# Two cross-attention layers with a channel-attention branch over eight batches

A Trainium2 kernel in raw Bass, and a series of changes to it. Each change is traced through the code, then its result is given.

The kernel runs ten slots as a software pipeline: in slot i batch i is in the layer-0 scores, batch i - 1 in the layer-0 output projection, batch i - 2 in layer 1, and batch i - 3 in its final addition. All matmul results pass through eight PSUM banks in rotation; `JOB` numbers the jobs, `use` waits for a bank's `free` count, and `full` tells the scalar or vector engine that a result is ready. Operands are split into a high and a low f32r part, so that a few matmuls together give nearly float32 products. Most softmax denominators are gathered by DMA from `u0`, `u1` and `uc`, inverted on the vector engine, stored to DRAM, and broadcast back into `rb0`, `rb1` and `rbc`. Five engine programs run side by side, and only semaphores order them against each other and against the DMAs.

## The inputs

The reference program's inputs, by name, type and shape:

~~~text
x: float32 [8, 256, 320]
ctx_768: float32 [8, 77, 192]
L0_xattn_Wq: float32 [320, 320]
L0_xattn_Wk: float32 [192, 320]
L0_xattn_Wv: float32 [192, 320]
L0_xattn_Wq_ca: float32 [4, 320]
L0_xattn_Wk_ca: float32 [192, 320]
L0_xattn_Wv_ca: float32 [192, 320]
L0_xattn_Wout: float32 [320, 320]
L0_xattn_b_out: float32 [320]
L1_xattn_Wq: float32 [320, 320]
L1_xattn_Wk: float32 [192, 320]
L1_xattn_Wv: float32 [192, 320]
L1_xattn_Wo: float32 [320, 320]
L1_xattn_bo: float32 [320]
~~~

## The kernel

This version passes the check below. Parts that the changes do not touch are left out, as marked.

~~~python
import concourse.bass as bass
from concourse import mybir
from contextlib import ExitStack
import numpy as np
B, SQ, H = 8, 256, 320
CTX, CAD, T = 77, 192, 4
QT = SQ // 128
CK = CAD // 2
HEADS0, D0, KEYS0 = 8, 40, CTX - T
HEADS1, D1, KEYS1 = 20, 16, CTX
HG0 = [3, 3, 2]
G0 = [h * D0 for h in HG0]
CCOL = HEADS0 * CAD
NC = CCOL // 128
PAIRS = HEADS0 // 2
HT = HEADS0 * T
SCALE0, SCALE1 = float(D0) ** -0.5, float(D1) ** -0.5
CA_ROW = 96
STACK = 9
WQ0C, WOC, WQ1C = H + CA_ROW - G0[2] + HT, 384, 384
KB, XK = 220, HEADS0 * (D0 + 1) + 24
HEADS_OF_TILE = [[0, 2, 4], [1, 3, 5], [6, 7]]
STRIPS1 = [(t, s) for t in range(3) for s in range(4)]
SLOTS, LAST = B + 2, B - 1
KT0 = 3 * WQ0C
def offsets(sizes):
    return [sum(sizes[:i]) for i in range(len(sizes))]
GO0, HO0 = offsets(G0), offsets(HG0)
SMALL = {"ident": 128, "head0": 3, "head8k": 24, "head8v": 24, "head96": HEADS0, "par": 2, "bias1": 3}
def job_order():
    out = []
    def jobs(batch, name, *idx):
        out.extend((name, i, batch) for i in (idx or (0,)))
# ... lines 34 to 110 left out
JOB = job_order()
# ... lines 112 to 139 left out
def xattn_kernel(nc, t):
    f32, f32r, bf16 = mybir.dt.float32, mybir.dt.float32r, mybir.dt.bfloat16
    ALU, ACT, AX = mybir.AluOpType, mybir.ActivationFunctionType, mybir.AxisListType.X
    es = ExitStack()
    with es:
        def sb(name, shape, dt=f32):
            return es.enter_context(nc.sbuf_tensor(name, shape, dt))
        def sem(name):
            return es.enter_context(nc.semaphore(name))
        def flat(buf):
            return buf if len(buf.shape) == 2 else buf[:, :, :].rearrange("p a n -> p (a n)")
        small = sb("small", [128, sum(SMALL.values())])
        o = offsets(list(SMALL.values()))
        ident, head0, head8k, head8v, head96, par, bias1 = (small[:, a:a + n] for a, n in zip(o, SMALL.values()))
        head8k, head8v = (m.rearrange("p (g h) -> p g h", g=3) for m in (head8k, head8v))
        sel = sb("sel", [128, 6, KEYS1], bf16)
        expand = sb("expand", [96, 2, SQ])
        wq0hi, wq0lo = (sb(n, [128, 3, WQ0C], f32r) for n in ("wq0hi", "wq0lo"))
        wq1hi, wq1lo = (sb(n, [128, 3, WQ1C], f32r) for n in ("wq1hi", "wq1lo"))
        wo0 = sb("wo0", [128, 2, 3, WOC], f32r)
        wo0hi, wo0lo = wo0[:, 0, :, :], wo0[:, 1, :, :]
        wo1hi, wo1lo = (sb(n, [128, 3, H], f32r) for n in ("wo1hi", "wo1lo"))
        wk2 = sb("wk2", [128, PAIRS, B * HT])
# ... lines 163 to 184 left out
        prob = sb("prob", [128, HEADS1 * SQ])
        p1 = prob[0:KEYS1, :].rearrange("p (h q) -> p h q", q=SQ)
        pc = prob[:, 0:QT * CCOL].rearrange("p (k n) -> p k n", k=QT)
        p0 = prob[0:KEYS0, QT * CCOL:QT * CCOL + HEADS0 * SQ].rearrange("p (h q) -> p h q", q=SQ)
        u0, u1, uc = sb("u0", [128, 4, SQ]), sb("u1", [128, 5, SQ]), sb("uc", [128, PAIRS, CAD])
        rb0, rb1, rbc = sb("rb0", [128, 3, SQ]), sb("rb1", [128, 3, SQ]), sb("rbc", [128, PAIRS, CAD])
        den0, den1, denc = sb("den0", [32, 64]), sb("den1", [64, 80]), sb("denc", [32, 48])
        rec0, rec1, recc = den0, den1, denc
        atu0, atu1 = sb("atu0", [128, 3, SQ]), sb("atu1", [128, 3, SQ])
        at0hi, at0lo = sb("at0hi", [128, 3, SQ], f32r), sb("at0lo", [128, 3, SQ], f32r)
        at1hi, at1lo = sb("at1hi", [128, 3, SQ], f32r), sb("at1lo", [128, 2, SQ], f32r)
        mx2, sum2, rc2 = (sb(n, [96, 2 * HEADS0]) for n in ("mx2", "sum2", "rc2"))
        sh2, e2, p2 = (sb(n, [96, 2 * HEADS0, T]) for n in ("sh2", "e2", "p2"))
        def inside(buf, at=0, n=H):
            return buf[0:CK, at:at + 2 * n].rearrange("p (j n) -> p j n", j=2)
        kp1flat = flat(kp1)
        enc = flat(u1)[0:CK, 0:2 * B * CTX].rearrange("p (j b k) -> p j b k", j=2, b=B)
        wk0, wv0, wk1 = inside(v1, 3 * PAIRS * 128), inside(flat(atu1)), inside(flat(q1), 0, WQ1C)
        ca_whole = kp1flat[0:3 * HT, 0:B * CAD]
        wkca, wvca = (inside(kp1flat, B * CAD + 2 * H * i) for i in range(2))
        wv1 = inside(flat(rb1))
        wq0t = v1[0:120, 0:3 * PAIRS * 128].rearrange("p (g n) -> p g n", g=3)
        wq0w = prob[:, 0:3 * WQ0C].rearrange("p (g n) -> p g n", g=3)
        wo0w, wq1w, wo1w = (flat(x1all)[:, a:a + n].rearrange("p (g n) -> p g n", g=3)
                            for a, n in ((0, 3 * WOC), (3 * WOC, 3 * WQ1C), (0, 3 * H)))
        kt0lo = prob[0:120, KT0:KT0 + 3 * B * KEYS0].rearrange("p (b g k) -> p b g k", g=3, b=B)
        sel_whole = flat(uc)[:, 0:6 * KEYS1]
        k2bd, v2bd = u0, atu0
# ... lines 213 to 218 left out
        bank = [es.enter_context(nc.psum_tensor(f"bank{i}", [128, 512], f32)) for i in range(8)]
        def dram(name, shape):
            return nc.dram_tensor(name, shape, f32, kind="Internal").ap()
# ... lines 222 to 231 left out
        ca_in, small_in, sel_in, expand_in = (sem(n) for n in ("ca_loaded", "small_loaded", "sel_loaded", "expand_loaded"))
        whi_ready, wlo_ready, sel_ready = sem("weights_high_ready"), sem("weights_low_ready"), sem("sel_ready")
        ca_hi, ca_split = sem("ca_high"), sem("ca_split")
        khi_ready, k2v2_masked = sem("k0_high_ready"), sem("k2_v2_masked")
        v2whi_ready = sem("v2w_high_ready")
        pool_init, dve_init, k_st, v2w_st = sem("pool_buffers_initialised"), sem("dve_buffers_initialised"), sem("k0_stored"), sem("v2w_stored")
        xt_in, xkeys_in, at0u_in, at1u_in = sem("xt_loaded"), sem("xkeys_loaded"), sem("at0_loaded"), sem("at1_loaded")
        k0s_in = [sem(f"k0s{i}_loaded") for i in range(2)]
        xhi_ready, xlo_ready, x1hi_ready, x1lo_ready = (sem(n) for n in ("xhi_ready", "xlo_ready", "x1hi_ready", "x1lo_ready"))
        kbd0_ready, cast_ready = sem("kbd0_ready"), sem("cast_ready")
        g_hi, g_copied, q0hi_ready, q0hi2_ready = sem("g_high"), sem("g_copied"), sem("q0hi_ready"), sem("q0hi2_ready")
        q_st, q0s_in, mtc_in = sem("q0_stored"), sem("q0_stack_loaded"), sem("mtc_placed")
        den0_in, den1_in, denc_in = (sem(n) for n in ("den0_gathered", "den1_gathered", "denc_gathered"))
# ... lines 245 to 257 left out
        def is_full(eng, name, i, batch):
            n = JOB[name, i, batch]
            eng.wait_ge(full[n % 8], n // 8 + 1)
        def drained(eng, name, batch, *idx):
            for i in idx:
                n = JOB[name, i, batch]
                eng.wait_ge(free[n % 8], n // 8 + 1)
        def ps_of(name, i, batch):
            return bank[JOB[name, i, batch] % 8]
        def free_of(name, i, batch):
            return free[JOB[name, i, batch] % 8]
        def full_of(name, i, batch):
            return full[JOB[name, i, batch] % 8]
        enc2_in = sem("enc_second_half_loaded")
        ones_ready = sem("ones_ready")
        block = es.enter_context(nc.Block())
        @block.sync
        def _(sp):
            def load_xt(b):
                sp.dma_start(xt[b % 2][:, :, :], t["xt"][b]).then_inc(xt_in, 16)
            def load_xkeys(b):
                sp.dma_start(flat(xkeys), t["xkeys"][b]).then_inc(xkeys_in, 16)
            def load_k0s(b):
                sp.dma_start(k0s[b % 2][0:2 * D0, :, :].bitcast(f32).rearrange("p (h g) k -> p h (g k)", g=3),
                             k_d.rearrange("(h d) v b n -> (d v) b h n", d=D0)[:, b]).then_inc(k0s_in[b % 2], 16)
                sp.dma_start(k0s[b % 2][2 * D0:3 * D0, :, :].bitcast(f32).rearrange("p (h g) k -> p h (g k)", g=3),
                             klo_d.rearrange("(h d) b n -> d b h n", d=D0)[:, b]).then_inc(k0s_in[b % 2], 16)
            def weight(dst, name, done):
                sp.dma_start(dst, t[name].rearrange("(j p) n -> p j n", p=CK)).then_inc(done, 16)
            def load_enc(half):
                n = 4 * CTX
                sp.dma_start(enc[:, :, 4 * half:4 * half + 4, :].rearrange("p j b k -> p j (b k)"),
                             t["enc"].rearrange("(j p) n -> p j n", p=CK)[:, :, n * half:n * half + n]).then_inc((enc_in, enc2_in)[half], 16)
# ... lines 291 to 296 left out
            sp.dma_start(ca_whole, t["ca"]).then_inc(ca_in, 16)
            weight(wv0, "wv0", wv0_in)
            weight(wkca, "wkca", wkca_in)
            weight(wvca, "wvca", wkca_in)
            sp.dma_start(wo0w, t["wo0"]).then_inc(wo0_in, 16)
            sp.dma_start(wq0t, t["wq0t"]).then_inc(wq0t_in, 16)
            drained(sp, "K0", 0, *range(6))
            for dst, part in ((k_d[:, 0], kt0hi[:, :, :, :].bitcast(f32)), (k_d[:, 1], kt0hi[:, :, :, :].bitcast(f32)), (klo_d, kt0lo)):
                sp.dma_start(dst.rearrange("r b n -> r (b n)"), part.rearrange("p b g k -> p (b g k)")).then_inc(k_st, 16)
            for i in range(SLOTS):
                b, c, d, e = i, i - 1, i - 2, i - 3
                s1, s2, s3, s4 = b < B, 0 <= c < B, 0 <= d < B, 0 <= e < B
                def load_rows1():
                    sp.wait_ge(u1_st, 64 * (d + 1))
                    if d:
                        sp.wait_ge(at1lo_ready, d)
                    rows = u1_d.rearrange("s j d q -> (s j d) q")
                    sp.dma_start(atu1[:, 0:2, :], rows[0:256].rearrange("(a p) q -> p a q", p=128)).then_inc(at1u_in, 16)
                    for odd in range(2):
                        sp.dma_start(atu1[64 * odd:64 * odd + 64, 2, :], rows[256:320]).then_inc(at1u_in, 16)
                def spread_reciprocals1():
                    sp.wait_ge(rec1_st, 16 * (d + 1))
                    if d:
                        sp.wait_ge(at1hi_ready, d)
                    heads = r1_d.rearrange("s (j q) -> (s j) q", q=SQ)
                    for k in range(2):
                        sp.dma_start(rb1[:, k, :], heads[8 * k:8 * k + 8].unsqueeze(1).to_broadcast([8, D1, SQ])).then_inc(rb1_in, 16)
                    for odd in range(2):
                        sp.dma_start(rb1[64 * odd:64 * odd + 64, 2, :], heads[16:20].unsqueeze(1).to_broadcast([4, D1, SQ])).then_inc(rb1_in, 16)
                def store_out(n):
                    drained(sp, *(("OUT", n, 0, 1) if n < LAST else ("OUL", n, 0, 1, 2)))
                    sp.dma_start(t["out"][n], x1[n % 3]).then_inc(out_st, 16)
                def load_v2w(n):
                    sp.dma_start(wo0[96:128, :, 2, :].bitcast(f32), v_d[n]).then_inc(v2w_in, 16)
                def store_channel_reciprocals(n):
                    sp.wait_ge(recc_ready, n + 1)
                    sp.dma_start(rc_d.rearrange("e n -> (e n)").rearrange("(p n) -> p n", p=32), recc[:, :]).then_inc(recc_st, 16)
                def spread_channel_reciprocals(n):
                    sp.wait_ge(recc_st, 16 * (n + 1))
                    for odd in range(2):
                        sp.dma_start(rbc[64 * odd:64 * odd + 48, :, :].rearrange("p a c -> p (a c)"),
                                     rc_d[odd].unsqueeze(0).to_broadcast([48, PAIRS * CAD])).then_inc(rbc_in, 16)
                if s2 and s1:
                    if c == 0:
# ... lines 341 to 357 left out
                    sp.dma_start(q0s[2 * D0:3 * D0, :, :].bitcast(f32).rearrange("p (h g) q -> p h (g q)", g=3), rows).then_inc(q0s_in, 16)
                if s1:
                    drained(sp, "M0", b, 0)
                    sp.dma_start(q0s[120:121, :, :].bitcast(f32), mt0[:, :].bitcast(f32)).then_inc(q0s_in, 16)
                    sp.dma_start(cast[96:97, :].bitcast(f32), mtc[:, :].bitcast(f32)).then_inc(mtc_in, 16)
                if i == 0:
                    load_xt(1)
                    load_xkeys(0)
                    weight(wv1, "wv1", wv1_in)
                    sp.dma_start(sel_whole, t["sel"]).then_inc(sel_in, 16)
                    weight(wk1, "wk1", wk1_in)
                    sp.dma_start(wq1w, t["wq1"]).then_inc(wq1_in, 16)
                    sp.dma_start(flat(expand), t["expand"]).then_inc(expand_in, 16)
                if s3 and d < LAST:
                    drained(sp, "PV1", d, 0, 1, 2)
                    for s in range(4):
                        sp.dma_start(u1_d[s].rearrange("j d q -> d j q"), u1[32 * s:32 * s + D1, :, :]).then_inc(u1_st, 16)
                if s1 and b:
                    load_xkeys(b)
                if s3 and d < LAST:
                    sp.wait_ge(rec1_ready, d + 1)
                    sp.dma_start(r1_d.rearrange("s n -> (s n)").rearrange("(p n) -> p n", p=64), rec1[:, :]).then_inc(rec1_st, 16)
                    if s1:
                        load_rows1()
                        spread_reciprocals1()
                    else:
                        spread_reciprocals1()
                        load_rows1()
                if s2 and b + 1 < B:
                    drained(sp, "O", c, 0, 1, 2)
                    load_xt(b + 1)
                if i == 0:
                    drained(sp, "V2W", 0, 0, 1)
                    for v, src in enumerate((v2whi.bitcast(f32), v2wlo.bitcast(f32))):
                        sp.dma_start(v_d.rearrange("(a b) r v n -> (b r) a v n", a=2)[:, :, v, :], src).then_inc(v2w_st, 16)
                    sp.wait_ge(whi_ready, 2)
                    sp.wait_ge(wlo_ready, 2)
# ... lines 395 to 401 left out
                if b + 1 < B:
                    load_k0s(b + 1)
                if s4 and b != LAST:
                    store_out(e)
                if s1:
                    sp.wait_ge(rec0_ready, b + 1)
                    sp.dma_start(r0_d.rearrange("e n -> (e n)").rearrange("(p n) -> p n", p=32), rec0[:, :]).then_inc(rec0_st, 16)
                    sp.wait_ge(u0_st, 32 * (b + 1))
                    if b:
                        sp.wait_ge(at0lo_ready, b)
                    rows = u0_d.rearrange("r (j q) -> (r j) q", q=SQ)
                    for odd in range(2):
                        sp.dma_start(atu0[0:120, odd, :], rows[192 * odd:192 * odd + 120]).then_inc(at0u_in, 16)
                    sp.dma_start(atu0[0:80, 2, :], u0b_d.rearrange("(o r) q -> r o q", o=2)[0:D0]).then_inc(at0u_in, 16)
                    if b == LAST:
                        store_channel_reciprocals(b)
                        spread_channel_reciprocals(b)
                    sp.wait_ge(rec0_st, 16 * (b + 1))
                    for odd in range(2):
                        sp.dma_start(rb0[0:120, odd, :], r0_d[odd].rearrange("(j q) -> j q", q=SQ)[0:3].unsqueeze(0).to_broadcast([D0, 3, SQ])).then_inc(rb0_in, 16)
                    sp.dma_start(rb0[0:80, 2, :], r0_d[:, 3 * SQ:4 * SQ].unsqueeze(0).to_broadcast([D0, 2, SQ])).then_inc(rb0_in, 16)
                    if b == LAST:
                        store_out(e)
# ... lines 425 to 428 left out
        def _(pe):
            mm, tr = nc.tensor.matmul, nc.tensor.transpose
            opened = [0]
            def use(name, i, batch):
                n = JOB[name, i, batch]
                assert n == opened[0], (name, i, batch)
                opened[0] += 1
                if n >= 8:
                    pe.wait_ge(free[n % 8], n // 8)
                return bank[n % 8]
            def products(out, whi, wlo, hi, lo, cols):
                for k in range(2):
                    mm(out, whi[:, k, cols], hi[:, k, :], start=k == 0, stop=False)
                    mm(out, whi[:, k, cols], lo[:, k, :], start=False, stop=False)
                    mm(out, wlo[:, k, cols], hi[:, k, :], start=False, stop=False)
                mm(out, whi[:, 2, cols], hi[:, 2, :], start=False, stop=False)
                return mm(out, wlo[:, 2, cols], hi[:, 2, :], start=False, stop=True)
# ... lines 446 to 456 left out
            def setup_k1():
                pe.wait_ge(wk1_in, 16)
                for i in range(6):
                    m, half = divmod(i, 2)
                    ps = use("K1", i, 0)
                    for j in range(2):
                        last = mm(ps[:, 0:4 * KEYS1], wk1[:, j, 128 * m:128 * m + 128], enc[:, j, 4 * half:4 * half + 4, :], start=j == 0, stop=j == 1)
                    last.then_inc(full_of("K1", i, 0), 1)
            def setup_v(name, w, keys, first, last_):
                for b in range(first, last_):
                    ps = use(name, b, 0)
                    for j in range(2):
                        last = mm(ps[0:keys, 0:H], enc[:, j, b, 0:keys], w[:, j, :], start=j == 0, stop=j == 1)
                    last.then_inc(full_of(name, b, 0), 1)
# ... lines 471 to 497 left out
            for i in range(SLOTS):
                b, c, d, f = i, i - 1, i - 2, i - 3
                s1, s2, s3, s4 = b < B, 0 <= c < B, 0 <= d < B, 0 <= f < B
                def layer1_scores(first, last_):
                    jobs = [(use("SC1", j, d), j) + STRIPS1[j] for j in range(first, last_)]
                    heads = 2 if first < 8 else 1
                    for e in range(heads):
                        for ps, j, t_, s in jobs:
                            r = slice(32 * s, 32 * s + 32)
                            mm(ps[0:KEYS1, e * SQ:(e + 1) * SQ], kp1[r, d, (2 * t_ + e) * KEYS1:(2 * t_ + e + 1) * KEYS1], q1[r, t_, :], start=True, stop=False)
                        for ps, j, t_, s in jobs:
                            last = mm(ps[0:KEYS1, e * SQ:(e + 1) * SQ], sel[32 * s:32 * s + 12, 2 * t_ + e, :], mt1[32 * s:32 * s + 12, :],
                                      start=False, stop=True)
                            if e == heads - 1:
                                last.then_inc(full_of("SC1", j, d), 1)
                def ca_maxima(first, last_):
                    for j in range(first, last_):
                        ps = use("CS", j, b)
                        for e in range(2):
                            k = (2 * j + e) * 128
                            last = mm(ps[:, e * SQ:(e + 1) * SQ], cast[0:96, k:k + 128], gst[0:96, :], start=True, stop=True)
                        last.then_inc(full_of("CS", j, b), 1)
# ... lines 520 to 529 left out
                def channel_products():
                    pe.wait_ge(hsc_ready, c + 1)
                    if c == 0:
                        drained(pe, "WK2", 0, 0, 1)
                    ps = use("S2", 0, c)
                    for half in range(2):
                        for p in range(PAIRS):
                            last = mm(ps[0:96, half * HT:(half + 1) * HT], uc[:, p, half * 96:(half + 1) * 96], wk2[:, p, c * HT:(c + 1) * HT],
                                      start=p == 0, stop=p == PAIRS - 1)
                    last.then_inc(full_of("S2", 0, c), 1)
                def expansion():
                    pe.wait_ge(p2_ready, c + 1)
                    if c == 0:
                        pe.wait_ge(expand_in, 16)
                    ps = use("EX", 0, c)
                    for half in range(2):
                        last = mm(ps[0:HT, 0:SQ], p2[:, half * HEADS0:(half + 1) * HEADS0, :].rearrange("p h t -> p (h t)"),
                                  expand[:, half, :], start=half == 0, stop=half == 1)
                    last.then_inc(full_of("EX", 0, c), 1)
                def output_projection_0():
                    if c == 0:
                        pe.wait_ge(whi_ready, 4)
                        pe.wait_ge(wlo_ready, 4)
                    pe.wait_ge(at0hi_ready, c + 1)
                    pe.wait_ge(at0lo_ready, c + 1)
                    pe.wait_ge(v2w_in, 16 * (c + 1))
                    outs = [use("O", m, c)[:, 0:SQ] for m in range(3)]
                    for m in range(3):
                        cols = slice(128 * m, 128 * m + 128)
                        for k in range(2):
                            mm(outs[m], wo0hi[0:120, k, cols], at0hi[0:120, k, :], start=k == 0, stop=False)
                            mm(outs[m], wo0hi[0:120, k, cols], at0lo[0:120, k, :], start=False, stop=False)
                            mm(outs[m], wo0lo[0:120, k, cols], at0hi[0:120, k, :], start=False, stop=False)
                    drained(pe, "EX", c, 0)
                    for m in range(3):
                        cols = slice(128 * m, 128 * m + 128)
                        mm(outs[m], wo0hi[:, 2, cols], at0hi[:, 2, :], start=False, stop=False)
                        mm(outs[m], wo0hi[:, 2, cols], at0lo[:, 2, :], start=False, stop=False)
                        mm(outs[m], wo0lo[:, 2, cols], at0hi[:, 2, :], start=False, stop=True).then_inc(full_of("O", m, c), 1)
# ... lines 569 to 577 left out
                if s1:
# ... lines 579 to 584 left out
                    ps = use("Q", 1, b)
                    products(ps[:, 0:SQ], wq0hi, wq0lo, xhi, xlo, slice(240, 368)).then_inc(full_of("Q", 1, b), 1)
                if s3:
                    pe.wait_ge(m_split, d + 1)
                    ps = use("M1", 0, d)
                    for q in range(QT):
                        last = tr(ps[:, q * 128:(q + 1) * 128], negm1[:, q, :], ident[:, :])
                    last.then_inc(full_of("M1", 0, d), 1)
                if s2 and not s1:
                    channel_products()
                if i == 0:
                    pe.wait_ge(wv0_in, 16)
                    setup_v("V0", wv0, KEYS0, 0, 3)
                    setup_ca()
                if i == 1:
                    pe.wait_ge(wv1_in, 16)
                    setup_v("V1", wv1, KEYS1, 0, 4)
                if s3:
                    drained(pe, "M1", d, 0)
                    if d == 0:
                        pe.wait_ge(sel_ready, 1)
                    layer1_scores(0, 4)
                    layer1_scores(4, 8)
                def last_values(k):
                    drained(pe, "SC1", d, *range(4 * k, 4 * k + 4))
# ... lines 610 to 736 left out
                if b == LAST:
                    pe.wait_ge(xkeys_in, 16 * (b + 1))
                    channel_values(0)
                    channel_values(1)
                if s2:
# ... lines 742 to 746 left out
                    ps = use("Q1", 1, c)
                    products(ps[:, 0:SQ], wq1hi, wq1lo, x1hi, x1lo, slice(256, 384)).then_inc(full_of("Q1", 1, c), 1)
                if b < LAST:
                    pe.wait_ge(xkeys_in, 16 * (b + 1))
                    channel_values(0)
                if s2:
# ... lines 753 to 766 left out
                    output_projection(1, d)
        @block.scalar
        def _(act):
            def copy(out, in_):
                return nc.scalar.activation(out, in_, ACT.Copy)
            def split_x(b):
                act.wait_ge(xt_in, 16 * (b + 1))
                copy(flat(xhi), flat(xt[b % 2])).then_inc(xhi_ready, 1)
            def layer1_exp(d):
                for j in range(12):
                    h, n = (2 * j, 2) if j < 8 else (8 + j, 1)
                    is_full(act, "SC1", j, d)
                    nc.scalar.activation(p1[:, h:h + n, :].rearrange("p h q -> p (h q)"), ps_of("SC1", j, d)[0:KEYS1, 0:n * SQ], ACT.Exp, scale=SCALE1)\
                        .then_inc(free_of("SC1", j, d), 1)
            split_x(0)
            act.wait_ge(wq0_in, 16)
            copy(flat(wq0hi), wq0w.rearrange("p g n -> p (g n)")).then_inc(whi_ready, 1)
            act.wait_ge(dve_init, 1)
            for i in range(6):
                half, g = divmod(i, 3)
                is_full(act, "K0", i, 0)
                copy(kt0hi[0:G0[g], 4 * half:4 * half + 4, g, :], ps_of("K0", i, 0)[0:G0[g], 0:4 * KEYS0].rearrange("p (b k) -> p b k", b=4))\
                    .then_inc(khi_ready, 1)
            for i in range(SLOTS):
                b, c, d, f = i, i - 1, i - 2, i - 3
                s1, s2, s3, s4 = b < B, 0 <= c < B, 0 <= d < B, 0 <= f < B
                if s1:
# ... lines 794 to 796 left out
                    ps = ps_of("Q", 1, b)
                    copy(gst[0:HT, :], ps[CA_ROW:CA_ROW + HT, 0:SQ]).then_inc(g_hi, 1)
                    copy(q0hi[0:G0[2], 2, :], ps[0:G0[2], 0:SQ]).then_inc(q0hi2_ready, 1)
                    act.wait_ge(g_hi, b + 1)
                    copy(gst[2 * HT:3 * HT, :], gst[0:HT, :].bitcast(f32)).then_inc(g_copied, 1)
                if i == 0:
                    act.wait_ge(wo0_in, 16)
# ... lines 804 to 821 left out
                def copy_rows():
                    act.wait_ge(at0_ready, c + 1)
                    copy(at0hi[0:120, 0:2, :], atu0[0:120, 0:2, :])
                    copy(at0hi[0:80, 2, :], atu0[0:80, 2, :]).then_inc(at0hi_ready, 1)
                def exp2():
                    drained(act, "S2", c, 0)
                    nc.scalar.activation(e2[:, :, :], sh2[:, :, :], ACT.Exp, scale=SCALE0).then_inc(e2_ready, 1)
                if s2 and not s1:
                    copy_rows()
# ... lines 831 to 835 left out
                def gather_layer1():
                    drained(act, "PV1", d, 0, 1, 2)
                    act.dma_start(den1[:, :], u1[D1:128:32, :, :]).then_inc(den1_in, 16)
                def copy_values(k):
                    n = 2 if k < 2 else 1
                    is_full(act, "PV1", k, d)
                    copy(u1[:, 2 * k:2 * k + n, :].rearrange("p a q -> p (a q)"), ps_of("PV1", k, d)[:, 0:n * SQ]).then_inc(free_of("PV1", k, d), 1)
# ... lines 843 to 869 left out
                if s1:
                    def channel_exp(k):
                        for q in range(QT):
                            j = 2 * k + q
                            is_full(act, "CT", j, b)
                            nc.scalar.activation(pc[:, q, k * 512:(k + 1) * 512], ps_of("CT", j, b)[:, :], ACT.Exp, scale=SCALE0)\
                                .then_inc(free_of("CT", j, b), 1)
                    channel_exp(0)
                    channel_exp(1)
                    if b:
                        act.wait_ge(u0_st, 32 * b)
                        act.wait_ge(den0_in, 16 * b)
                    for k in range(2):
                        is_full(act, "PV0", k, b)
                        copy(u0[:, 2 * k:2 * k + 2, :].rearrange("p a q -> p (a q)"), ps_of("PV0", k, b)[:, :]).then_inc(free_of("PV0", k, b), 1)
                    channel_exp(2)
                    drained(act, "PV0", b, 0, 1)
                    act.dma_start(den0[:, :], u0[D0:128:64, :, :]).then_inc(den0_in, 16)
                def copy_channel():
                    for j in range(2):
                        is_full(act, "CU", j, b)
                        copy(uc[:, 2 * j:2 * j + 2, :].rearrange("p a c -> p (a c)"), ps_of("CU", j, b)[:, 0:2 * CAD]).then_inc(free_of("CU", j, b), 1)
                    drained(act, "CU", b, 0, 1)
                    act.dma_start(denc[:, :], uc[D0:128:64, :, :]).then_inc(denc_in, 16)
                if b == LAST:
                    drained(act, "S2", c, 0)
# ... lines 896 to 909 left out
                if i == 0:
                    act.wait_ge(wq1_in, 16)
                    copy(flat(wq1hi), wq1w.rearrange("p g n -> p (g n)")).then_inc(whi_ready, 1)
                    act.wait_ge(wo1_in, 16)
                    copy(flat(wo1hi), wo1w.rearrange("p g n -> p (g n)")).then_inc(whi_ready, 1)
        @block.vector
        def _(dve):
            tt, cp = nc.vector.tensor_tensor, nc.vector.tensor_copy
            def reduce_max_neg(out, in_):
                return nc.vector.tensor_reduce(out=out, in_=in_, axis=AX, op=ALU.max, negate=True)
# ... lines 920 to 931 left out
            dve.wait_ge(whi_ready, 1)
            tt(flat(wq0lo), wq0w.rearrange("p g n -> p (g n)"), flat(wq0hi).bitcast(f32), ALU.subtract).then_inc(wlo_ready, 1)
            for i in range(6):
                half, g = divmod(i, 3)
                dve.wait_ge(khi_ready, i + 1)
                tt(kt0lo[0:G0[g], 4 * half:4 * half + 4, g, :], ps_of("K0", i, 0)[0:G0[g], 0:4 * KEYS0].rearrange("p (b k) -> p b k", b=4),
                   kt0hi[0:G0[g], 4 * half:4 * half + 4, g, :].bitcast(f32), ALU.subtract).then_inc(free_of("K0", i, 0), 1)
            def mask_ca(i, mask, dst):
                is_full(dve, "CA", i, 0)
                for g in range(3):
                    r = G0[g]
                    last = tt(dst[0:r, g, :].rearrange("p (b h t) -> p b h t", b=B, h=HEADS0),
                              ps_of("CA", i, 0)[0:r, g * B * T:(g + 1) * B * T].rearrange("p (b t) -> p b t", t=T).unsqueeze(2).to_broadcast([r, B, HEADS0, T]),
                              mask[0:r, g, :].unsqueeze(1).unsqueeze(3).to_broadcast([r, B, HEADS0, T]), ALU.mult)
                last.then_inc(free_of("CA", i, 0), 1)
            for i in range(SLOTS):
                b, c, d, f = i, i - 1, i - 2, i - 3
                s1, s2, s3, s4 = b < B, 0 <= c < B, 0 <= d < B, 0 <= f < B
                def ca_maxima(*idx):
                    for j in idx:
                        is_full(dve, "CS", j, b)
                        reduce_max_neg(negmc[:, 2 * j:2 * j + 2], ps_of("CS", j, b)[:, :].rearrange("p (e k) -> p e k", e=2))\
                            .then_inc(free_of("CS", j, b), 1)
                def layer1_maxima(q):
                    for s in range(4):
                        is_full(dve, "SM1", 4 * q + s, c)
                        reduce_max_neg(negm1[:, q, 32 * s:32 * s + 5], ps_of("SM1", 4 * q + s, c)[:, 0:5 * KEYS1].rearrange("p (h k) -> p h k", k=KEYS1))\
                            .then_inc(free_of("SM1", 4 * q + s, c), 1)
                def layer1_out(k, f):
                    drained(dve, "O", f, 0, 1, 2)
                    is_full(dve, "OUT", k, f)
                    for m in (0, 1) if k == 0 else (2,):
                        r = 128 if m < 2 else 64
                        last = nc.vector.scalar_tensor_tensor(out=x1[f % 3][0:r, m, :], in0=ps_of("OUT", k, f)[0:r, (m % 2) * SQ:(m % 2 + 1) * SQ],
                                                              scalar=bias1[0:r, m:m + 1], in1=x1[f % 3][0:r, m, :], op0=ALU.add, op1=ALU.add)
                    last.then_inc(free_of("OUT", k, f), 1)
                def layer0_rows():
                    dve.wait_ge(at0u_in, 48 * (c + 1))
                    dve.wait_ge(rb0_in, 48 * (c + 1))
                    tt(atu0[0:120, 0:2, :], atu0[0:120, 0:2, :], rb0[0:120, 0:2, :], ALU.mult)
                    tt(atu0[0:80, 2, :], atu0[0:80, 2, :], rb0[0:80, 2, :], ALU.mult).then_inc(at0_ready, 1)
                def channel_reciprocals(n):
                    dve.wait_ge(denc_in, 16 * (n + 1))
                    nc.vector.reciprocal(recc[:, :], denc[:, :]).then_inc(recc_ready, 1)
                def layer1_reciprocals():
                    dve.wait_ge(den1_in, 16 * (d + 1))
                    nc.vector.reciprocal(rec1[:, :], den1[:, :]).then_inc(rec1_ready, 1)
                def layer1_rows(n):
                    dve.wait_ge(at1u_in, 48 * (n + 1))
                    dve.wait_ge(rb1_in, 64 * (n + 1))
                    tt(flat(atu1), flat(atu1), flat(rb1), ALU.mult).then_inc(at1_step, 1)
                    dve.wait_ge(at1_step, n + 1)
                    cp(flat(at1hi), flat(atu1)).then_inc(at1hi_ready, 1)
                def layer0_reciprocals():
                    dve.wait_ge(den0_in, 16 * (b + 1))
                    nc.vector.reciprocal(rec0[:, :], den0[:, :]).then_inc(rec0_ready, 1)
                def copy_negated_maxima():
                    is_full(dve, "M1", 0, d)
                    cp(mt1[:, :], ps_of("M1", 0, d)[:, 0:SQ]).then_inc(free_of("M1", 0, d), 1)
                if s2 and s1:
                    channel_reciprocals(c)
                if s1:
                    dve.wait_ge(q0hi_ready, b + 1)
                    tt(q0lo[0:120, 0:2, :].rearrange("p g q -> p (g q)"), ps_of("Q", 0, b)[0:120, :],
                       q0hi[0:120, 0:2, :].bitcast(f32).rearrange("p g q -> p (g q)"), ALU.subtract).then_inc(free_of("Q", 0, b), 1)
                if s3:
                    copy_negated_maxima()
                if d == LAST:
                    layer1_rows(f)
                if s1:
# ... lines 1002 to 1004 left out
                    dve.wait_ge(q0hi2_ready, b + 1)
                    tt(q0lo[0:G0[2], 2, :], ps[0:G0[2], 0:SQ], q0hi[0:G0[2], 2, :].bitcast(f32), ALU.subtract).then_inc(free_of("Q", 1, b), 1)
                if i > 1 and s2:
                    layer0_rows()
# ... lines 1009 to 1025 left out
                        reduce_max_neg(dst, src).then_inc(free_of("SM", j, b), 1)
                if i == 1:
                    layer0_rows()
                if s2 and s1:
                    dve.wait_ge(rbc_in, 32 * (c + 1))
                    tt(flat(uc), flat(uc), flat(rbc), ALU.mult).then_inc(hsc_ready, 1)
                if s1:
                    is_full(dve, "M0", 0, b)
                    cp(mtc[:, :], ps_of("M0", 0, b)[0:NC, SQ:SQ + 128])
                    cp(mt0[:, :], ps_of("M0", 0, b)[0:STACK, 0:SQ]).then_inc(free_of("M0", 0, b), 1)
                if s2:
                    is_full(dve, "S2", 0, c)
                    s2t = ps_of("S2", 0, c)[0:96, 0:2 * HT].rearrange("p (h t) -> p h t", t=T)
                    nc.vector.reduce_max(mx2[:, :], s2t, AX).then_inc(soft2, 1)
                    dve.wait_ge(soft2, 3 * c + 1)
                    tt(sh2[:, :, :], s2t, mx2[:, :].unsqueeze(2).to_broadcast([96, 2 * HEADS0, T]), ALU.subtract).then_inc(free_of("S2", 0, c), 1)
                if d == LAST - 1:
                    layer1_out(1, f)
                    layer1_out(0, f)
                if s2:
                    dve.wait_ge(e2_ready, c + 1)
                    nc.vector.reduce_sum(sum2[:, :], e2[:, :, :], AX).then_inc(soft2, 1)
                    dve.wait_ge(soft2, 3 * c + 2)
                    nc.vector.reciprocal(rc2[:, :], sum2[:, :]).then_inc(soft2, 1)
                    dve.wait_ge(soft2, 3 * c + 3)
                    tt(p2[:, :, :], e2[:, :, :], rc2[:, :].unsqueeze(2).to_broadcast([96, 2 * HEADS0, T]), ALU.mult).then_inc(p2_ready, 1)
                if s4 and s1:
                    layer1_out(0, f)
                if i == 0:
                    for half in range(2):
                        dve.wait_ge(v2whi_ready, half + 1)
                        tt(v2wlo[:, half, :], ps_of("V2W", half, 0)[:, 0:WOC], v2whi[:, half, :].bitcast(f32), ALU.subtract)\
                            .then_inc(free_of("V2W", half, 0), 1)
                    dve.wait_ge(sel_in, 16)
                    cp(flat(sel), sel_whole).then_inc(sel_ready, 1)
                if i == 1:
                    for k in range(6):
                        m, half = divmod(k, 2)
                        is_full(dve, "K1", k, 0)
                        for e in range(2 if m < 2 else 1):
                            last = nc.vector.tensor_scalar(kp1[:, 4 * half:4 * half + 4, (2 * m + e) * KEYS1:(2 * m + e + 1) * KEYS1],
                                                           ps_of("K1", k, 0)[:, 0:4 * KEYS1].rearrange("p (b k) -> p b k", k=KEYS1),
                                                           par[:, e:e + 1], None, ALU.mult)
                        last.then_inc(free_of("K1", k, 0), 1)
                if s2:
                    is_full(dve, "EX", 0, c)
                    cp(at0hi[96:128, 2, :], ps_of("EX", 0, c)[0:HT, 0:SQ]).then_inc(ex_hi, 1)
                    dve.wait_ge(ex_hi, c + 1)
                    tt(at0lo[96:128, 2, :], ps_of("EX", 0, c)[0:HT, 0:SQ], at0hi[96:128, 2, :].bitcast(f32), ALU.subtract)\
# ... lines 1075 to 1077 left out
                if s2:
                    if c >= 3:
                        dve.wait_ge(out_st, 16 * (c - 2))
                    for m in range(3):
                        is_full(dve, "O", m, c)
                        tt(x1[c % 3][:, m, :], ps_of("O", m, c)[:, 0:SQ], xt[c % 2][:, m, :], ALU.add).then_inc(free_of("O", m, c), 1)
                    drained(dve, "O", c, 0, 1, 2)
                    cp(flat(x1hi), flat(x1[c % 3])).then_inc(x1hi_ready, 1)
                if d == LAST - 1:
                    layer1_reciprocals()
# ... lines 1088 to 1093 left out
                if d == LAST:
                    for k in range(3):
# ... lines 1096 to 1098 left out
                        is_full(dve, "PVD", k, d)
                        tt(whole[:, k, :], ps_of("PVD", k, d)[:, 0:SQ], rden[:, k, :], ALU.mult).then_inc(free_of("PVD", k, d), 1)
                if d == LAST:
                    layer1_out(0, f)
# ... lines 1103 to 1112 left out
                if s2:
                    layer1_maxima(1)
                    drained(dve, "SM1", c, *range(8))
                    strips = negm1[:, :, :].rearrange("p q (s k) -> p q s k", s=4)
                    cp(mrnd[:, :, :, :], strips[:, :, :, 0:6]).then_inc(m_rounded, 1)
                    dve.wait_ge(m_rounded, c + 1)
                    tt(strips[:, :, :, 6:12], strips[:, :, :, 0:6], mrnd[:, :, :, :], ALU.subtract).then_inc(m_split, 1)
        @block.gpsimd
        def _(pool):
# ... lines 1122 to 1124 left out
            def split_x(b):
                pool.wait_ge(xhi_ready, b + 1)
                tt(flat(xlo), flat(xt[b % 2])[:, 0:2 * SQ], flat(xhi)[:, 0:2 * SQ].bitcast(f32), ALU.subtract).then_inc(xlo_step, 1)
                pool.wait_ge(xlo_step, b + 1)
                tt(xhi[64:128, 2, :], xt[b % 2][64:128, 2, :], xhi[64:128, 2, :].bitcast(f32), ALU.subtract).then_inc(xlo_ready, 1)
                pool.wait_ge(xlo_ready, b + 1)
            def build_cast(b):
                tt(cast[0:96, :].rearrange("p (h c) -> p h c", c=CAD), ca[:, b, :].bitcast(f32).unsqueeze(1).to_broadcast([96, HEADS0, CAD]),
                   head96[0:96, :].unsqueeze(2).to_broadcast([96, HEADS0, CAD]), ALU.mult).then_inc(cast_ready, 1)
            def build_kbd0(b):
                for g in range(3):
                    r, h = G0[g], HG0[g]
                    last = tt(kbd0[0:r, KB * g:KB * g + h * KEYS0].rearrange("p (h k) -> p h k", k=KEYS0),
                              kt0hi[0:r, b, g, :].bitcast(f32).unsqueeze(1).to_broadcast([r, h, KEYS0]),
                              head0[0:r, 0:h].unsqueeze(2).to_broadcast([r, h, KEYS0]), ALU.mult)
                last.then_inc(kbd0_ready, 1)
            def split_weight(hi, lo, whole, loaded, n):
                pool.wait_ge(loaded, 16)
                pool.wait_ge(whi_ready, n)
                tt(lo, whole, hi.bitcast(f32), ALU.subtract).then_inc(wlo_ready, 1)
# ... lines 1145 to 1216 left out
_OUT = (B, 128, 3, SQ)
def kernel(**inputs):
# ... lines 1219 to 1222 left out
    def tiles(w, sizes, double):
        out = np.zeros((128, len(sizes), w.shape[1]), np.float32)
        for g, o in enumerate(offsets(sizes)):
            out[0:sizes[g], g] = w[o:o + sizes[g]]
        if double:
            out[64:128, 2] = out[0:64, 2]
        return out
# ... lines 1230 to 1266 left out
    for name, v in arrays.items():
        feed["in_" + name] = np.ascontiguousarray(v, dtype=np.float32)
        t[name] = nc.dram_tensor("in_" + name, v.shape, f32, kind="ExternalInput").ap()
    t["out"] = nc.dram_tensor("out_t", _OUT, f32, kind="ExternalOutput").ap()
# ... lines 1271 to 1275 left out
~~~

## The check

Each version is built for the chip and then run in the instruction-level simulator with its race detector on. The run must end, and the outputs must be finite and agree with the reference within bounds. A version can fail by a data race (a PSUM bank conflict among them), a semaphore race, a deadlock, NaN or inf, wrong values, a read of memory that it has not written, or a refusal by the build. The simulator fills memory that was never written with NaN and refuses most reads of bytes that still belong to an earlier tile.

## Change 1, to the kernel above

~~~diff
--- before.py
+++ after.py
@@ -188,8 +188,9 @@
         p0 = prob[0:KEYS0, QT * CCOL:QT * CCOL + HEADS0 * SQ].rearrange("p (h q) -> p h q", q=SQ)
         u0, u1, uc = sb("u0", [128, 4, SQ]), sb("u1", [128, 5, SQ]), sb("uc", [128, PAIRS, CAD])
         rb0, rb1, rbc = sb("rb0", [128, 3, SQ]), sb("rb1", [128, 3, SQ]), sb("rbc", [128, PAIRS, CAD])
-        den0, den1, denc = sb("den0", [32, 64]), sb("den1", [64, 80]), sb("denc", [32, 48])
-        rec0, rec1, recc = den0, den1, denc
+        den0, rec0 = sb("den0", [128, 16]), sb("rec0", [128, 16])
+        den1, rec1 = sb("den1", [128, 40]), sb("rec1", [128, 40])
+        denc, recc = sb("denc", [128, 12]), sb("recc", [128, 12])
         atu0, atu1 = sb("atu0", [128, 3, SQ]), sb("atu1", [128, 3, SQ])
         at0hi, at0lo = sb("at0hi", [128, 3, SQ], f32r), sb("at0lo", [128, 3, SQ], f32r)
         at1hi, at1lo = sb("at1hi", [128, 3, SQ], f32r), sb("at1lo", [128, 2, SQ], f32r)
@@ -330,7 +331,7 @@
                     sp.dma_start(wo0[96:128, :, 2, :].bitcast(f32), v_d[n]).then_inc(v2w_in, 16)
                 def store_channel_reciprocals(n):
                     sp.wait_ge(recc_ready, n + 1)
-                    sp.dma_start(rc_d.rearrange("e n -> (e n)").rearrange("(p n) -> p n", p=32), recc[:, :]).then_inc(recc_st, 16)
+                    sp.dma_start(rc_d.rearrange("e n -> (e n)").rearrange("(p n) -> p n", p=128), recc[:, :]).then_inc(recc_st, 16)
                 def spread_channel_reciprocals(n):
                     sp.wait_ge(recc_st, 16 * (n + 1))
                     for odd in range(2):
@@ -376,7 +377,7 @@
                     load_xkeys(b)
                 if s3 and d < LAST:
                     sp.wait_ge(rec1_ready, d + 1)
-                    sp.dma_start(r1_d.rearrange("s n -> (s n)").rearrange("(p n) -> p n", p=64), rec1[:, :]).then_inc(rec1_st, 16)
+                    sp.dma_start(r1_d.rearrange("s n -> (s n)").rearrange("(p n) -> p n", p=128), rec1[:, :]).then_inc(rec1_st, 16)
                     if s1:
                         load_rows1()
                         spread_reciprocals1()
~~~

The change gives den0, den1, denc and rec0, rec1, recc separate 128-partition buffers and writes the rc_d and r1_d stores with p=128. Two things are to be checked: whether the r0_d store, still written with p=32, takes the elements of rec0 in the order the rb0 loads expect, and whether each gather into den0, den1 and denc fills the elements its reciprocal reads.

`u0[D0:128:64, :, :]` names partitions 40 and 104 with 4 × 256 elements each, 2048 in all, and the new `den0` holds 128 × 16 = 2048. `reciprocal(rec0[:, :], den0[:, :])` keeps every position. The p=32 view of `r0_d` is 32 × 64 = 2048 consecutive elements. The kernel above already pairs [32, 64] with [2, 4, 256] in one DMA, so unlike shapes are walked element by element. Element k of `rec0` becomes element k of `r0_d`, and the rb0 loads read each row as `(j q)` with q = 256, the gather's own order.

The other gathers carry 4 × 5 × 256 = 5120 = 128 × 40 and 2 × 4 × 192 = 1536 = 128 × 12 elements. Each reciprocal waits for one full DMA count of 16 per batch, so it reads only gathered elements.

With the aliases, each store had to end before the next gather wrote the same bytes. The next reciprocal waits for that gather, so the separate `rec` buffers are not overwritten under a store either.

Verdict: it passes the check.

Result: the version passed the check.

## Change 2, to the kernel above

This one passes the check and is taken as given; some later changes start from it.

~~~diff
--- before.py
+++ after.py
@@ -235,7 +235,8 @@
         khi_ready, k2v2_masked = sem("k0_high_ready"), sem("k2_v2_masked")
         v2whi_ready = sem("v2w_high_ready")
         pool_init, dve_init, k_st, v2w_st = sem("pool_buffers_initialised"), sem("dve_buffers_initialised"), sem("k0_stored"), sem("v2w_stored")
-        xt_in, xkeys_in, at0u_in, at1u_in = sem("xt_loaded"), sem("xkeys_loaded"), sem("at0_loaded"), sem("at1_loaded")
+        xt_in = [sem(f"xt{i}_loaded") for i in range(2)]
+        xkeys_in, at0u_in, at1u_in = sem("xkeys_loaded"), sem("at0_loaded"), sem("at1_loaded")
         k0s_in = [sem(f"k0s{i}_loaded") for i in range(2)]
         xhi_ready, xlo_ready, x1hi_ready, x1lo_ready = (sem(n) for n in ("xhi_ready", "xlo_ready", "x1hi_ready", "x1lo_ready"))
         kbd0_ready, cast_ready = sem("kbd0_ready"), sem("cast_ready")
@@ -274,7 +275,7 @@
         @block.sync
         def _(sp):
             def load_xt(b):
-                sp.dma_start(xt[b % 2][:, :, :], t["xt"][b]).then_inc(xt_in, 16)
+                sp.dma_start(xt[b % 2][:, :, :], t["xt"][b]).then_inc(xt_in[b % 2], 16)
             def load_xkeys(b):
                 sp.dma_start(flat(xkeys), t["xkeys"][b]).then_inc(xkeys_in, 16)
             def load_k0s(b):
@@ -300,6 +301,7 @@
             weight(wvca, "wvca", wkca_in)
             sp.dma_start(wo0w, t["wo0"]).then_inc(wo0_in, 16)
             sp.dma_start(wq0t, t["wq0t"]).then_inc(wq0t_in, 16)
+            load_xt(1)
             drained(sp, "K0", 0, *range(6))
             for dst, part in ((k_d[:, 0], kt0hi[:, :, :, :].bitcast(f32)), (k_d[:, 1], kt0hi[:, :, :, :].bitcast(f32)), (klo_d, kt0lo)):
                 sp.dma_start(dst.rearrange("r b n -> r (b n)"), part.rearrange("p b g k -> p (b g k)")).then_inc(k_st, 16)
@@ -361,7 +363,6 @@
                     sp.dma_start(q0s[120:121, :, :].bitcast(f32), mt0[:, :].bitcast(f32)).then_inc(q0s_in, 16)
                     sp.dma_start(cast[96:97, :].bitcast(f32), mtc[:, :].bitcast(f32)).then_inc(mtc_in, 16)
                 if i == 0:
-                    load_xt(1)
                     load_xkeys(0)
                     weight(wv1, "wv1", wv1_in)
                     sp.dma_start(sel_whole, t["sel"]).then_inc(sel_in, 16)
@@ -383,9 +384,6 @@
                     else:
                         spread_reciprocals1()
                         load_rows1()
-                if s2 and b + 1 < B:
-                    drained(sp, "O", c, 0, 1, 2)
-                    load_xt(b + 1)
                 if i == 0:
                     drained(sp, "V2W", 0, 0, 1)
                     for v, src in enumerate((v2whi.bitcast(f32), v2wlo.bitcast(f32))):
@@ -505,6 +503,8 @@
                         for ps, j, t_, s in jobs:
                             r = slice(32 * s, 32 * s + 32)
                             mm(ps[0:KEYS1, e * SQ:(e + 1) * SQ], kp1[r, d, (2 * t_ + e) * KEYS1:(2 * t_ + e + 1) * KEYS1], q1[r, t_, :], start=True, stop=False)
+                        if first == e == 0:
+                            drained(pe, "M1", d, 0)
                         for ps, j, t_, s in jobs:
                             last = mm(ps[0:KEYS1, e * SQ:(e + 1) * SQ], sel[32 * s:32 * s + 12, 2 * t_ + e, :], mt1[32 * s:32 * s + 12, :],
                                       start=False, stop=True)
@@ -770,7 +770,7 @@
             def copy(out, in_):
                 return nc.scalar.activation(out, in_, ACT.Copy)
             def split_x(b):
-                act.wait_ge(xt_in, 16 * (b + 1))
+                act.wait_ge(xt_in[b % 2], 16 * (b // 2 + 1))
                 copy(flat(xhi), flat(xt[b % 2])).then_inc(xhi_ready, 1)
             def layer1_exp(d):
                 for j in range(12):
@@ -778,6 +778,8 @@
                     is_full(act, "SC1", j, d)
                     nc.scalar.activation(p1[:, h:h + n, :].rearrange("p h q -> p (h q)"), ps_of("SC1", j, d)[0:KEYS1, 0:n * SQ], ACT.Exp, scale=SCALE1)\
                         .then_inc(free_of("SC1", j, d), 1)
+            def load_xt(b):
+                act.dma_start(xt[b % 2][:, :, :], t["xt"][b]).then_inc(xt_in[b % 2], 16)
             split_x(0)
             act.wait_ge(wq0_in, 16)
             copy(flat(wq0hi), wq0w.rearrange("p g n -> p (g n)")).then_inc(whi_ready, 1)
@@ -874,6 +876,9 @@
                             is_full(act, "CT", j, b)
                             nc.scalar.activation(pc[:, q, k * 512:(k + 1) * 512], ps_of("CT", j, b)[:, :], ACT.Exp, scale=SCALE0)\
                                 .then_inc(free_of("CT", j, b), 1)
+                    if i and b + 1 < B:
+                        drained(act, "O", c, 0, 1, 2)
+                        load_xt(b + 1)
                     channel_exp(0)
                     channel_exp(1)
                     if b:
~~~

## Change 3, on top of change 2

~~~diff
--- before.py
+++ after.py
@@ -384,6 +384,9 @@
                     else:
                         spread_reciprocals1()
                         load_rows1()
+                if s2 and b + 1 < B:
+                    drained(sp, "O", c, 0, 1, 2)
+                    load_xt(b + 1)
                 if i == 0:
                     drained(sp, "V2W", 0, 0, 1)
                     for v, src in enumerate((v2whi.bitcast(f32), v2wlo.bitcast(f32))):
@@ -600,7 +603,6 @@
                     pe.wait_ge(wv1_in, 16)
                     setup_v("V1", wv1, KEYS1, 0, 4)
                 if s3:
-                    drained(pe, "M1", d, 0)
                     if d == 0:
                         pe.wait_ge(sel_ready, 1)
                     layer1_scores(0, 4)
~~~

The change adds a load_xt(b + 1) on the sync queue beside the scalar queue's, and removes the wait on M1 ahead of layer1_scores. Two things are to be checked: whether the sel matmuls read mt1 only after copy_negated_maxima has written it, and whether writes to xt[(b + 1) % 2] and increments of xt_in are ordered against each other and split_x.

`copy_negated_maxima` writes `mt1` and raises `free_of("M1", 0, d)`. `layer1_scores(0, 4)` still holds `drained(pe, "M1", d, 0)` under `if first == e == 0:`, behind the four kp1 matmuls and ahead of the first sel matmul. Later sel matmuls follow on the same tensor queue, so `mt1` is read only after its copy.

In slot 1, b = 1 and c = 0. The sync queue waits for the three O jobs of batch 0 and issues `load_xt(2)`. The scalar queue waits for the same three jobs and issues `load_xt(2)` too. Both write all of `xt[0]` and both add 16 to `xt_in[0]`, which stood at 16. Neither waits for the other's increment. The Trainium skill's page on DMA states that only a completion semaphore orders two DMAs, so the two writes of `xt[0]` race.

The count is a second fault: batch 2 leaves `xt_in[0]` at 48, the value `split_x(4)` awaits, so that wait no longer proves that batch 4 landed. The double write in slot 1 comes earlier.

Verdict: it fails with a data race.

Result: the version failed with a data race.

~~~text
RaceCondition: Single-core race (core 0)
WRITE(xt0) without proper synchronization with prior op WRITE(xt0) that updates xt0_loaded to 32, but this WRITE only waited on xt0_loaded >= 16. Both are SDMA packets (numbered per (queue, engine) ring, over the whole run, in the order their producers registered them): prior is packets on HWDGE queue of SP (qSPDynamicHW) engines 0,1,2,3,4,5,6,7,8,9,10,11,12,13,14,15 (#53 on engine 0); current is packets on HWDGE queue of Activation (qActDynamicHW) engines 0,1,2,3,4,5,6,7,8,9,10,11,12,13,14,15 (#2 on engine 0): different DMA queues, and nothing but a waited semaphore orders packets across queu [cut]
[cut]
~~~

## Change 4, on top of change 2

~~~diff
--- before.py
+++ after.py
@@ -600,7 +600,6 @@
                     pe.wait_ge(wv1_in, 16)
                     setup_v("V1", wv1, KEYS1, 0, 4)
                 if s3:
-                    drained(pe, "M1", d, 0)
                     if d == 0:
                         pe.wait_ge(sel_ready, 1)
                     layer1_scores(0, 4)
~~~

The change removes the tensor engine's wait on M1 ahead of layer1_scores and keeps the one inside it, before the first sel matmuls. Two things are to be checked: whether kp1 and q1 are complete when the first score matmuls read them, and whether every matmul that reads mt1 follows the remaining wait.

`pe.wait_ge(m_split, d + 1)` stands ahead of the M1 transposes, and so ahead of `layer1_scores`. `m_split` is raised by the last instruction of the vector loop body. Between it and `copy_negated_maxima` in the next slot, the vector queue holds only `channel_reciprocals` and the `q0lo` subtraction, and neither writes `kp1` or `q1`. `kp1` is written for all batches under `if i == 1:`, ahead of the first `m_split`. The SM1 scores behind `m_split`, whose negated maxima `mt1` carries, must be products of the same `kp1` and `q1`, made earlier on the tensor queue, and the printed Q1 products of batch c come after these scores. Both operands are complete.

`first == e == 0` is true in `layer1_scores(0, 4)` at e = 0, after four kp1 matmuls and before its first sel matmul. The e = 1 group, `layer1_scores(4, 8)` and the remaining strips follow on the same queue. The awaited count is raised by the copy into `mt1` itself.

The next copy into `mt1` needs the next M1 transposes, which the tensor engine completes after these matmuls. Dropping a wait closes no circle.

Verdict: it passes the check.

Result: the version passed the check.

## Change 5, on top of change 4

~~~diff
--- before.py
+++ after.py
@@ -503,8 +503,6 @@
                         for ps, j, t_, s in jobs:
                             r = slice(32 * s, 32 * s + 32)
                             mm(ps[0:KEYS1, e * SQ:(e + 1) * SQ], kp1[r, d, (2 * t_ + e) * KEYS1:(2 * t_ + e + 1) * KEYS1], q1[r, t_, :], start=True, stop=False)
-                        if first == e == 0:
-                            drained(pe, "M1", d, 0)
                         for ps, j, t_, s in jobs:
                             last = mm(ps[0:KEYS1, e * SQ:(e + 1) * SQ], sel[32 * s:32 * s + 12, 2 * t_ + e, :], mt1[32 * s:32 * s + 12, :],
                                       start=False, stop=True)
~~~

The change removes the wait on M1 inside layer1_scores, between the kp1 matmuls and the sel matmuls. Two things are to be checked: whether the write of mt1 by copy_negated_maxima is ordered before the sel matmuls that read it, and whether the free count of the bank M1 used is reached before that bank's next job writes it.

`copy_negated_maxima` waits until M1 is full, then writes `mt1` and raises `free_of("M1", 0, d)`. On the tensor queue `m_split` covers `negm1` and `sel_ready` covers `sel`; the removed line was the one that awaited the copy. Slot 2 is the first with `s3`, so at d = 0 nothing has written `mt1`. After the M1 transposes the tensor engine issues four kp1 matmuls and goes straight to a sel matmul on `mt1[0:12]`. The vector queue still has `channel_reciprocals` and the `q0lo` subtraction ahead of the copy, and the copy needs M1's full count as well. No wait puts the copy first.

No `use` stands between M1 and the scores in slot 2. With M1 as job n, SC1 0 to 3 are n + 1 to n + 4, and SC1 7 is n + 8. Its `use` awaits M1's drain, so the bank is safe, and so are strips 4 to 7, whose four `use` calls precede their matmuls.

Strips 0 to 3 remain without any order: their sel matmuls read an `mt1` that has not been written yet.

Verdict: it reads memory that it has not written, or goes out of bounds.

Result: the version read memory that it had not written, or went out of bounds.

~~~text
RuntimeError: Attempt to read data for sbuf tensor mt1 (id: 41) accessed memory that's uninitialized
~~~

## Change 6, on top of change 1

~~~diff
--- before.py
+++ after.py
@@ -406,7 +406,7 @@
                     store_out(e)
                 if s1:
                     sp.wait_ge(rec0_ready, b + 1)
-                    sp.dma_start(r0_d.rearrange("e n -> (e n)").rearrange("(p n) -> p n", p=32), rec0[:, :]).then_inc(rec0_st, 16)
+                    sp.dma_start(r0_d.rearrange("e n -> (e n)").rearrange("(p n) -> p n", p=128), rec0[:, :]).then_inc(rec0_st, 16)
                     sp.wait_ge(u0_st, 32 * (b + 1))
                     if b:
                         sp.wait_ge(at0lo_ready, b)
~~~

The change writes the r0_d store with p=128 instead of p=32, with rec0 as its source. Two things are to be checked: whether r0_d receives its elements in the order in which the rb0 loads read heads and queries, and whether the store has finished reading rec0 before layer0_reciprocals writes it for the next batch.

`den0` is filled from partitions 40 and 104 of `u0`, 1024 elements each, in flat order e × 1024 + 256 × j + q. The reciprocal keeps positions, so partition p of `rec0` holds flat elements 16p to 16p + 15. With p=128 the view of `r0_d` is 128 rows of 16 consecutive elements, the same split. Each row of `r0_d` therefore holds four groups of 256. The rb0 loads take groups 0 to 2 of row `odd` through `(j q)` and group 3 through `3 * SQ:4 * SQ`.

Sync stops at `sp.wait_ge(rec0_st, 16 * (b + 1))` before the three rb0 loads, which add 48 to `rb0_in`. In the next slot `layer0_rows` waits for `48 * (c + 1)`, and the M0 copies of the new batch stand behind it on the vector queue, for `i == 1` as for `i > 1`. Those copies supply the `mt0` row that sync places in `q0s` for the new scores. `layer0_reciprocals` waits for `den0_in`, gathered after the new PV0. The store has ended before `rec0` is written.

Verdict: it passes the check.

Result: the version passed the check.

## Change 7, on top of change 6

~~~diff
--- before.py
+++ after.py
@@ -331,7 +331,7 @@
                     sp.dma_start(wo0[96:128, :, 2, :].bitcast(f32), v_d[n]).then_inc(v2w_in, 16)
                 def store_channel_reciprocals(n):
                     sp.wait_ge(recc_ready, n + 1)
-                    sp.dma_start(rc_d.rearrange("e n -> (e n)").rearrange("(p n) -> p n", p=128), recc[:, :]).then_inc(recc_st, 16)
+                    sp.dma_start(rc_d.rearrange("e n -> (e n)").rearrange("(p n) -> p n", p=32), recc[:, :]).then_inc(recc_st, 16)
                 def spread_channel_reciprocals(n):
                     sp.wait_ge(recc_st, 16 * (n + 1))
                     for odd in range(2):
~~~

The change writes the rc_d store with p=32 instead of p=128, while recc stays a 128-partition buffer of 12 columns. Two things are to be checked: whether the build accepts the two sides of this store with their different shapes, and whether rc_d holds the reciprocals in the order spread_channel_reciprocals reads them into rbc.

`recc[:, :]` has 128 × 12 = 1536 elements and the p=32 view of `rc_d` has 32 × 48 = 1536. The version it starts from already builds `act.dma_start(denc[:, :], uc[D0:128:64, :, :])`, which pairs [128, 12] with [2, 4, 192], so a DMA needs equal totals and not equal shapes. The regrouping lies on the DRAM side. `recc` is passed whole, with its partitions in dim 0, as in the store that this one replaces.

The gather walks partition 40 and then 104 of `uc`, 4 × 192 = 768 elements each. The reciprocal keeps positions. Rows of 12 in the source and rows of 48 in the destination are both consecutive, so element k of `recc` lands at element k of `rc_d` for either p. `rc_d[odd]` is then the 768 reciprocals of one half in pair and channel order, and `spread_channel_reciprocals` copies that row to 48 partitions of `rbc` as `p (a c)`. It first waits for `recc_st` at `16 * (n + 1)`, the full count of the store.

Verdict: it passes the check.

Result: the version passed the check.

## Change 8, on top of change 6

~~~diff
--- before.py
+++ after.py
@@ -188,9 +188,8 @@
         p0 = prob[0:KEYS0, QT * CCOL:QT * CCOL + HEADS0 * SQ].rearrange("p (h q) -> p h q", q=SQ)
         u0, u1, uc = sb("u0", [128, 4, SQ]), sb("u1", [128, 5, SQ]), sb("uc", [128, PAIRS, CAD])
         rb0, rb1, rbc = sb("rb0", [128, 3, SQ]), sb("rb1", [128, 3, SQ]), sb("rbc", [128, PAIRS, CAD])
-        den0, rec0 = sb("den0", [128, 16]), sb("rec0", [128, 16])
-        den1, rec1 = sb("den1", [128, 40]), sb("rec1", [128, 40])
-        denc, recc = sb("denc", [128, 12]), sb("recc", [128, 12])
+        den0, den1, denc = sb("den0", [32, 64]), sb("den1", [64, 80]), sb("denc", [32, 48])
+        rec0, rec1, recc = den0, den1, denc
         atu0, atu1 = sb("atu0", [128, 3, SQ]), sb("atu1", [128, 3, SQ])
         at0hi, at0lo = sb("at0hi", [128, 3, SQ], f32r), sb("at0lo", [128, 3, SQ], f32r)
         at1hi, at1lo = sb("at1hi", [128, 3, SQ], f32r), sb("at1lo", [128, 2, SQ], f32r)
~~~

The change restores den0, den1 and denc to 32, 64 and 32 partitions with rec0, rec1 and recc as their aliases, and leaves the three stores at p=128. Two things are to be checked: whether the stores move these buffers in the element order r0_d, r1_d and rc_d need, and whether each store ends before the next gather overwrites its source.

`rec0`, `rec1` and `recc` become names of `den0` [32, 64], `den1` [64, 80] and `denc` [32, 48]: 2048, 5120 and 1536 elements. The p=128 views are 128 × 16, 128 × 40 and 128 × 12, equal totals over consecutive DRAM elements. The gathers pair unlike shapes too, such as [2, 4, 256] with a two-dimensional buffer. Element k goes to element k, and in-place reciprocals keep positions.

Sync awaits each store's 16 increments before it spreads the values. Behind `rec0_st`, in the next slot, stand the loads of `mt0` and `mtc`, on which the next PV0 and its gather rest.

Behind `rec1_st` stands `load_xt(b + 1)`; the scalar engine copies that batch's Q into `gst` ahead of `gather_layer1`. In slot 8 `copy_rows` awaits rows fed by rb0 loads issued behind `rec1_st`. `recc_st` precedes `rbc_in`, `hsc_ready`, S2, EX, O and the Q1 products, and `channel_values` follows those on the tensor queue. For the last batch the scalar engine awaits S2. Every gather finds its buffer stored.

Verdict: it passes the check.

Result: the version passed the check.

## Change 9, on top of change 4

~~~diff
--- before.py
+++ after.py
@@ -153,7 +153,7 @@
         ident, head0, head8k, head8v, head96, par, bias1 = (small[:, a:a + n] for a, n in zip(o, SMALL.values()))
         head8k, head8v = (m.rearrange("p (g h) -> p g h", g=3) for m in (head8k, head8v))
         sel = sb("sel", [128, 6, KEYS1], bf16)
-        expand = sb("expand", [96, 2, SQ])
+        expand = sb("expand", [96, 2, SQ], f32r)
         wq0hi, wq0lo = (sb(n, [128, 3, WQ0C], f32r) for n in ("wq0hi", "wq0lo"))
         wq1hi, wq1lo = (sb(n, [128, 3, WQ1C], f32r) for n in ("wq1hi", "wq1lo"))
         wo0 = sb("wo0", [128, 2, 3, WOC], f32r)
@@ -194,7 +194,9 @@
         at0hi, at0lo = sb("at0hi", [128, 3, SQ], f32r), sb("at0lo", [128, 3, SQ], f32r)
         at1hi, at1lo = sb("at1hi", [128, 3, SQ], f32r), sb("at1lo", [128, 2, SQ], f32r)
         mx2, sum2, rc2 = (sb(n, [96, 2 * HEADS0]) for n in ("mx2", "sum2", "rc2"))
-        sh2, e2, p2 = (sb(n, [96, 2 * HEADS0, T]) for n in ("sh2", "e2", "p2"))
+        sh2, e2 = (sb(n, [96, 2 * HEADS0, T]) for n in ("sh2", "e2"))
+        p2 = sh2
+        p2hi, p2lo = (sb(n, [96, 2 * HEADS0, T], f32r) for n in ("p2hi", "p2lo"))
         def inside(buf, at=0, n=H):
             return buf[0:CK, at:at + 2 * n].rearrange("p (j n) -> p j n", j=2)
         kp1flat = flat(kp1)
@@ -203,6 +205,7 @@
         ca_whole = kp1flat[0:3 * HT, 0:B * CAD]
         wkca, wvca = (inside(kp1flat, B * CAD + 2 * H * i) for i in range(2))
         wv1 = inside(flat(rb1))
+        expand_whole = flat(rb0)[0:96, 0:2 * SQ]
         wq0t = v1[0:120, 0:3 * PAIRS * 128].rearrange("p (g n) -> p g n", g=3)
         wq0w = prob[:, 0:3 * WQ0C].rearrange("p (g n) -> p g n", g=3)
         wo0w, wq1w, wo1w = (flat(x1all)[:, a:a + n].rearrange("p (g n) -> p g n", g=3)
@@ -269,6 +272,8 @@
             return free[JOB[name, i, batch] % 8]
         def full_of(name, i, batch):
             return full[JOB[name, i, batch] % 8]
+        expand_ready = sem("expand_ready")
+        p2_step = sem("p2_step")
         enc2_in = sem("enc_second_half_loaded")
         ones_ready = sem("ones_ready")
         block = es.enter_context(nc.Block())
@@ -368,7 +373,7 @@
                     sp.dma_start(sel_whole, t["sel"]).then_inc(sel_in, 16)
                     weight(wk1, "wk1", wk1_in)
                     sp.dma_start(wq1w, t["wq1"]).then_inc(wq1_in, 16)
-                    sp.dma_start(flat(expand), t["expand"]).then_inc(expand_in, 16)
+                    sp.dma_start(expand_whole, t["expand"]).then_inc(expand_in, 16)
                 if s3 and d < LAST:
                     drained(sp, "PV1", d, 0, 1, 2)
                     for s in range(4):
@@ -540,11 +545,13 @@
                 def expansion():
                     pe.wait_ge(p2_ready, c + 1)
                     if c == 0:
-                        pe.wait_ge(expand_in, 16)
+                        pe.wait_ge(expand_ready, 1)
                     ps = use("EX", 0, c)
                     for half in range(2):
-                        last = mm(ps[0:HT, 0:SQ], p2[:, half * HEADS0:(half + 1) * HEADS0, :].rearrange("p h t -> p (h t)"),
-                                  expand[:, half, :], start=half == 0, stop=half == 1)
+                        heads = slice(half * HEADS0, (half + 1) * HEADS0)
+                        for v, part in enumerate((p2hi, p2lo)):
+                            last = mm(ps[0:HT, 0:SQ], part[:, heads, :].rearrange("p h t -> p (h t)"), expand[:, half, :],
+                                      start=half == v == 0, stop=half == v == 1)
                     last.then_inc(full_of("EX", 0, c), 1)
                 def output_projection_0():
                     if c == 0:
@@ -1052,7 +1059,11 @@
                     dve.wait_ge(soft2, 3 * c + 2)
                     nc.vector.reciprocal(rc2[:, :], sum2[:, :]).then_inc(soft2, 1)
                     dve.wait_ge(soft2, 3 * c + 3)
-                    tt(p2[:, :, :], e2[:, :, :], rc2[:, :].unsqueeze(2).to_broadcast([96, 2 * HEADS0, T]), ALU.mult).then_inc(p2_ready, 1)
+                    tt(p2[:, :, :], e2[:, :, :], rc2[:, :].unsqueeze(2).to_broadcast([96, 2 * HEADS0, T]), ALU.mult).then_inc(p2_step, 1)
+                    dve.wait_ge(p2_step, 2 * c + 1)
+                    cp(p2hi[:, :, :], p2[:, :, :]).then_inc(p2_step, 1)
+                    dve.wait_ge(p2_step, 2 * c + 2)
+                    tt(p2lo[:, :, :], p2[:, :, :], p2hi[:, :, :].bitcast(f32), ALU.subtract).then_inc(p2_ready, 1)
                 if s4 and s1:
                     layer1_out(0, f)
                 if i == 0:
@@ -1062,6 +1073,8 @@
                             .then_inc(free_of("V2W", half, 0), 1)
                     dve.wait_ge(sel_in, 16)
                     cp(flat(sel), sel_whole).then_inc(sel_ready, 1)
+                    dve.wait_ge(expand_in, 16)
+                    cp(flat(expand), expand_whole).then_inc(expand_ready, 1)
                 if i == 1:
                     for k in range(6):
                         m, half = divmod(k, 2)
~~~

The change stages expand in rb0 and copies it to f32r, places p2 in sh2, and splits p2 into p2hi and p2lo for the expansion matmuls. Two things are to be checked: whether expand_whole is copied out before the first reciprocals land in rb0, and whether reads and writes of sh2, p2hi and p2lo are ordered across exp2, expansion and the next batch.

`expand_whole` lies in `rb0`, and slot 0 of the vector program copies it out after `expand_in`. The M0 copies stand ahead of that copy, and at i = 0 only the V2W subtractions and the `sel` copy run between. Sync issues the expand load after M0 is drained, so no circle arises. The first rb0 loads follow `rec0_ready`, whose reciprocal needs the `den0` gather after PV0, and those scores use `mt0` from M0. The reciprocal therefore stands behind the copy on the vector queue.

`sh2` is written by the vector engine and read by `exp2`. The write of `p2` into the same bytes follows `dve.wait_ge(e2_ready, c + 1)`, so `exp2` has finished. `p2_step` rises twice per batch: the copy to `p2hi` waits for 2c + 1 and the subtraction into `p2lo` for 2c + 2. `expansion` waits for `p2_ready` at c + 1.

In the same slot the vector engine waits for `is_full(dve, "EX", 0, c)`, raised by the last of the four matmuls. The next batch's writes of `sh2`, `p2hi` and `p2lo` come later on that queue.

Verdict: it passes the check.

Result: the version passed the check.
